# A change to a kernel

A Trainium2 kernel in raw Bass for eight cores. Each change is traced through the code before it is run; then its result is given, and at the end why.

## The inputs

From the reference program:

~~~python
kernel_name = 'mk_prb_d1_jaxref_4096_f13b20'
def setup_inputs(seed: int = 0):
    np.random.seed(seed)
    _w = jnp.asarray
    def _L0_attn_setup():
        import jax, jax.numpy as jnp
        import numpy as np
        B, S, D = (1, 2048, 4096)
        H = 32
        QL = 1536
        KVL = 512
        DN = 128
        DR = 64
        DV = 128
        BASE = 10000.0
        FACTOR = 40.0
        BFAST, BSLOW = (32.0, 1.0)
        OLD_CTX = 4096.0
        MSCALE = 1.0
        def _yarn_inv_freq():
            freqs = 1.0 / BASE ** (jnp.arange(0, DR, 2, dtype=jnp.float32) / DR)
            wavelengths = 2.0 * jnp.pi / freqs
            ramp = jnp.clip((wavelengths / OLD_CTX - BSLOW) / (BFAST - BSLOW), 0.0, 1.0)
            scale = 1.0 - ramp + ramp * FACTOR
            return (freqs / scale, MSCALE)
        def _apply_rope(x, inv_freq, mscale):
            seq = x.shape[-2]
            pos = jnp.arange(seq, dtype=jnp.float32)
            f = jnp.concatenate([pos[:, None] * inv_freq[None, :]] * 2, axis=-1)
            cos = jnp.cos(f) * mscale
            sin = jnp.sin(f) * mscale
            half = DR // 2
            x1, x2 = (x[..., :half], x[..., half:])
            c1, c2 = (cos[:, :half], cos[:, half:])
            s2 = sin[:, half:]
            return jnp.concatenate([x1 * c1 - x2 * s2, x1 * s2 + x2 * c2], axis=-1)
        key = jax.random.key(seed)
        ks = jax.random.split(key, 10)
        def glorot(k, shape):
            lim = np.sqrt(6.0 / (shape[0] + shape[1])).astype(np.float32)
            return jax.random.uniform(k, shape, jnp.float32, -lim, lim)
        return {'hidden_states': jax.random.normal(ks[0], (B, S, D), jnp.float32), 'w_q_down': glorot(ks[1], (D, QL)), 'w_q_up_nope': glorot(ks[2], (QL, H * DN)), 'w_q_up_rope': glorot(ks[3], (QL, H * DR)), 'w_kv_down': glorot(ks[4], (D, KVL)), 'w_k_rope': glorot(ks[5], (D, DR)), 'w_uk': glorot(ks[6], (H * DN, KVL)), 'w_uv': glorot(ks[7], (H * DV, KVL)), 'w_out': glorot(ks[8], (H * DV, D))}
    _L0_attn_in = _L0_attn_setup()
    def _L0_ffn_setup():
        import jax, jax.numpy as jnp
        import numpy as np
        BATCH, SEQ, D = (2, 2048, 4096)
        K, TOPK, RANK = (64, 16, 16)
        ALPHA = 32.0
        SCALING = ALPHA / RANK
        key = jax.random.key(seed)
        k1, k2, k3, k4 = jax.random.split(key, 4)
        x = jax.random.normal(k1, (BATCH, SEQ, D), dtype=jnp.float32)
        A = jax.random.normal(k2, (K, RANK, D), dtype=jnp.float32) * 0.02
        B = jax.random.normal(k3, (K, D, RANK), dtype=jnp.float32) * 0.02
        Wr = jax.random.normal(k4, (K, D), dtype=jnp.float32) * 0.02
        return {'x': x, 'A': A, 'B': B, 'Wr': Wr}
    _L0_ffn_in = _L0_ffn_setup()
    _d = {
        "L0_attn_hidden_states": _L0_attn_in["hidden_states"],
        "L0_attn_w_q_down": _L0_attn_in["w_q_down"],
        "L0_attn_w_q_up_nope": _L0_attn_in["w_q_up_nope"],
        "L0_attn_w_q_up_rope": _L0_attn_in["w_q_up_rope"],
        "L0_attn_w_kv_down": _L0_attn_in["w_kv_down"],
        "L0_attn_w_k_rope": _L0_attn_in["w_k_rope"],
        "L0_attn_w_uk": _L0_attn_in["w_uk"],
        "L0_attn_w_uv": _L0_attn_in["w_uv"],
        "L0_attn_w_out": _L0_attn_in["w_out"],
        "L0_ffn_A": _L0_ffn_in["A"],
        "L0_ffn_B": _L0_ffn_in["B"],
        "L0_ffn_Wr": _L0_ffn_in["Wr"],
    }
    _x0 = _d["L0_attn_hidden_states"]
    _d["L0_attn_hidden_states"] = jax.random.normal(jax.random.fold_in(jax.random.key(seed), 1), (2, 4096, 4096), dtype=_x0.dtype)
    del _x0
    return _d
~~~

## The kernel

This version passes the check below. Parts that the changes do not touch are left out, as marked.

~~~python
import math
from contextlib import ExitStack
import numpy as np
import ml_dtypes
import concourse.bass as bass
import concourse.mybir as mybir
from concourse.bass_utils import run_bass_kernel_spmd
BF16 = mybir.dt.bfloat16
F32 = mybir.dt.float32
ALU = mybir.AluOpType
ACT = mybir.ActivationFunctionType
AX = mybir.AxisListType.X
B_, S_, D_ = 2, 4096, 4096
H_, QL_, KVL_, DN_, DR_, DV_ = 32, 1536, 512, 128, 64, 128
NE_, RK_ = 64, 16
NTOK = 1024
SCALE = 1.0 / math.sqrt(float(DN_ + DR_))
NEG_BIG = -1.0e9
EPS = 1e-5
bf16 = ml_dtypes.bfloat16
def view3(t_ap, inner):
    n = t_ap.shape[1] // inner
    return t_ap.rearrange("p (c j) -> p c j", c=n)
def build_nc():
    nc = bass.Bass("TRN2", target_bir_lowering=False)
    def din(name, shape, dtype=F32):
        return nc.dram_tensor(name, list(shape), dtype, kind="ExternalInput").ap()
    XKV = din("xkv", (S_, D_))
    XOWN = din("xown", (NTOK, D_))
    WQD = din("wqd", (12, 128, 4096))
    WQN = din("wqn", (32, 128, 1536))
    WQR = din("wqr", (2, 128, 12288))
    WKVC = din("wkvc", (128, 32, 576))
    WUKT = din("wukT", (H_, 128, 512))
    WUVP = din("wuvP", (H_ // 2, 128, 1024))
    WOUT = din("wout", (32, 128, 4096))
    A2 = din("a2", (8, 128, 4096))
    B2 = din("b2", (8, 128, 4096))
    WRT = din("wrt", (128, 2048))
    C_IDB = din("c_idb", (128, 128), BF16)
    C_IDF = din("c_idf", (128, 128), F32)
    C_MASK = din("c_mask", (128, 512), BF16)
    COSQ = din("cosq", (NTOK, DR_))
    SINQ = din("sinq", (NTOK, DR_))
    COSK = din("cosk", (S_, DR_))
    SINK = din("sink", (S_, DR_))
    QNS = nc.dram_tensor("qnope_scr", [128, H_, NTOK], BF16, kind="Internal").ap()
    QRS = nc.dram_tensor("qrope_scr", [128, 16, NTOK], BF16, kind="Internal").ap()
    HGS = nc.dram_tensor("hg_scr", [128, 8, NTOK], BF16, kind="Internal").ap()
    ATS = nc.dram_tensor("attn_scr", [128, H_, NTOK], BF16, kind="Internal").ap()
    WKVCC = nc.dram_tensor("wkvc_c", [128, 18432], BF16, kind="Internal").ap()
    OUT = nc.dram_tensor("out_own", [NTOK, D_], F32, kind="ExternalOutput").ap()
    es = ExitStack()
    with es:
        def sem(name):
            return es.enter_context(nc.semaphore(name))
        def sbuf(name, shape, dtype):
            return es.enter_context(nc.sbuf_tensor(name, list(shape), dtype))
        idb = sbuf("idb", (128, 128), BF16)
        idf = sbuf("idf", (128, 128), F32)
        mask2 = sbuf("mask2", (128, 512), BF16)
        stats = sbuf("stats", (128, 48), F32)
        top16 = sbuf("top16", (128, 16), F32)
# ... lines 64 to 73 left out
        ST = {}
# ... lines 75 to 80 left out
        SB_BYTES = 204800
        big = sbuf("big", (128, SB_BYTES), mybir.dt.uint8)
        def at(name, shape, dtype, off):
            nbytes = int(np.prod(shape[1:])) * mybir.dt.size(dtype)
            assert off % 32 == 0 and off + nbytes <= SB_BYTES, (name, off, nbytes)
            return nc.alloc_sbuf_tensor_at(name, list(shape), dtype,
                                           offset=nc.lookup_mloc(big).addr + off)
        xnfmB = at("xnfmB", (128, 32768), BF16, 0)
# ... lines 89 to 116 left out
        ckvfm = at("ckvfm", (128, 16384), BF16, 96256)
        krp = at("krp", (128, 2048), BF16, 129024)
        kh = [at(f"kh{i}", (128, 4096), BF16, 8192 * i) for i in range(2)]
        vv = [at(f"vv{i}", (128, 8192), BF16, 16384 + 16384 * i) for i in range(2)]
        probs = [at(f"probs{i}", (128, 1024), BF16, 49152 + 2048 * i) for i in range(20)]
        qn = [at(f"qn{i}", (128, 1024), BF16, 90112 + 2048 * i) for i in range(2)]
        wukb = [at(f"wukb{i}", (128, 512), BF16, 94208 + 1024 * i) for i in range(2)]
        probsT = [at(f"probsT{i}", (128, 8192), BF16, 133120 + 16384 * i) for i in range(2)]
        qr = [at(f"qr{i}", (128, 1024), BF16, 165888 + 2048 * i) for i in range(2)]
        wuvb = [at(f"wuvb{i}", (128, 1024), BF16, 169984 + 2048 * i) for i in range(2)]
        attnstg = [at(f"attnstg{i}", (128, 1024), BF16, 174080 + 2048 * i) for i in range(2)]
# ... lines 128 to 132 left out
        ps = [es.enter_context(nc.psum_tensor(f"ps{i}", [128, 1024], F32))
              for i in range(4)]
        def bank(i):
            return ps[i // 2][:, (i % 2) * 512:(i % 2) * 512 + 512]
        def bankb(i):
            return ps[i // 2][:].bitcast(BF16)[:, (i % 2) * 1024:(i % 2) * 1024 + 1024]
        def pair(i):
            return ps[i][:]
        c_in = sem("c_in")
        stage = sem("stage")
# ... lines 143 to 176 left out
        def R(nm, slot):
            return ST[nm + ("Z" if slot else "")]
        def stage_end(e, k):
            e.drain().then_inc(stage, 1)
            e.wait_ge(stage, 5 * k)
# ... lines 182 to 187 left out
        groups = ([("cq", i) for i in range(12)] + [("rt", 0)]
                  + [("h", i) for i in range(8)] + [("qn", i) for i in range(32)])
        NG = len(groups)
        ev_v, ev_s, stg_n = [], [], []
        nv = ns = nst = 0
        for kind, i in groups:
            by_v = kind in ("rt", "h") or i % 2 == 0
            nv += by_v
            ns += not by_v
            ev_v.append(nv if by_v else None)
            ev_s.append(None if by_v else ns)
            stg_n.append(nst if kind in ("h", "qn") else None)
            nst += kind in ("h", "qn")
        head_units = []
        for p in (3, 2, 1, 0):
            for u in range(p + 1):
                for qt in (2 * p + 1, 2 * p):
                    head_units.append((p, qt, u, 2 * u, min(2, qt + 1 - 2 * u)))
        NU = len(head_units)
        NT = H_ * NU
# ... lines 208 to 210 left out
        n_first = len(jobs)
        job_at = {}
        K_AT = (0, 1, 2, 3, 5, 6, 7, 9)
        V_AT = (11, 12, 13, 14, 15, 16, 17, 18)
        for tick in range(NT + 11):
            h, j = divmod(tick, NU)
            job = None
            if j in (4, 8, 10) and h:
# ... lines 219 to 225 left out
            if job:
                job_at[tick] = len(jobs)
                jobs.append(job)
        BY_DVE = (4, 8, 10, 13, 19)
        job_tick = {n: t for t, n in job_at.items()}
        jv, js, ready = {}, {}, {}
        nv = ns = 0
        for n, job in enumerate(jobs):
            by_v = n % 2 == 0 if n < n_first else job_tick[n] % NU in BY_DVE
            if by_v:
                nv += 1
                jv[n] = nv
            else:
                ns += 1
                js[n] = ns
# ... lines 241 to 253 left out
        def sp_ln_load(e, st, ch, src):
            s = lnsem[st]
            sl = ch % 2
            if ch >= 2:
                e.wait_ge(s["xn"], ch - 1)
                e.wait_ge(s["sq"], ch - 1)
            e.dma_start(out=xbuf[sl][:, 0:2048], in_=src[:, 0:2048]).then_inc(s[f"x{sl}"], 16)
            e.dma_start(out=xbuf[sl][:, 2048:4096], in_=src[:, 2048:4096]).then_inc(s[f"x{sl}"], 16)
        def dve_ln_sum(e, st, ch):
            s = lnsem[st]
            sl = ch % 2
            e.wait_ge(s[f"x{sl}"], 32 * (ch // 2 + 1))
            e.drain()
            e.reduce_sum(R("xsum", sl), xbuf[sl][:, 0:2048], AX)
# ... lines 268 to 306 left out
        def act_ln_rstd(e, st, ch):
            s = lnsem[st]
            sl = ch % 2
            e.wait_ge(s["var"], ch + 1)
            if ch >= 2:
                e.wait_ge(s["xn"], ch - 1)
            e.drain()
            e.activation(R("lnv", sl), R("varv", sl), ACT.Ln)
            e.drain()
            e.activation(R("rstd", sl), R("lnv", sl), ACT.Exp,
                         scale=-0.5).then_inc(s["rstd"], 1)
        def pe_ln_trans(e, st, ch, banks):
            s = lnsem[st]
            nb = len(banks)
            e.wait_ge(s["xn"], ch + 1)
            for gi in range(4):
                bk = banks[gi % nb]
                done = ch * 2 + gi // 2 + 1 - nb // 2
                if done > 0:
                    e.wait_ge(s["tcv"] if gi % 2 == 0 else s["tcs"], done)
                for k in range(8):
                    dc = gi * 8 + k
                    t = e.transpose(bankb(bk)[:, k * 128:(k + 1) * 128],
                                    xn_tm[ch % 2][:, dc * 128:(dc + 1) * 128], idb[:])
                t.then_inc(s["tr"], 1)
        def dve_ln_copy(e, st, ch, banks, slab3, col):
            s = lnsem[st]
            for gi in (0, 2):
                e.wait_ge(s["tr"], 4 * ch + gi + 1)
                e.tensor_copy(slab3[:, gi * 8:(gi + 1) * 8, col:col + 128],
                              view3(bankb(banks[gi % len(banks)]), 128)).then_inc(s["tcv"], 1)
        def act_ln_copy(e, st, ch, banks, slab3, col):
            s = lnsem[st]
            for gi in (1, 3):
                e.wait_ge(s["tr"], 4 * ch + gi + 1)
                e.copy(slab3[:, gi * 8:(gi + 1) * 8, col:col + 128],
                       view3(bankb(banks[gi % len(banks)]), 128)).then_inc(s["tcs"], 1)
        OB = (4, 5, 6, 7)
        KBK = (6, 7)
        def pe_group(e, n):
# ... lines 347 to 349 left out
            if n >= 2:
                if ev_v[n - 2] is not None:
                    e.wait_ge(g_ev_v, ev_v[n - 2])
                else:
                    e.wait_ge(g_ev_s, ev_s[n - 2])
            nk = 12 if kind == "qn" else 32
            src = cq3 if kind == "qn" else xnfmB3
            wid = 64 if kind == "rt" else 128
            if (kind, i) == ("qn", 0):
                e.wait_ge(g_ev_s, 6)
            for dc in range(nk):
# ... lines 361 to 366 left out
        def pool_group_load(e, n):
# ... lines 368 to 375 left out
            elif kind == "h":
                e.dma_start(out=wbuf[sl][:], in_=A2[i]).then_inc(w_in[sl], 16)
            else:
                e.dma_start(out=wbuf[sl][:, 0:1536], in_=WQN[i]).then_inc(w_in[sl], 16)
        def dve_group_copy(e, n):
# ... lines 381 to 385 left out
            elif kind == "rt":
                e.tensor_copy(routf[:], pair(sl)[0:64, :]).then_inc(g_ev_v, 1)
            else:
                ss = stg_n[n] % 2
                if stg_n[n] >= 2:
                    e.wait_ge(stg_out[ss], 16 * (stg_n[n] // 2))
                if kind == "h":
                    e.wait_ge(gd_in, 16)
                    e.tensor_tensor(qn_stg[ss][:], pair(sl), gdup[:], ALU.mult).then_inc(g_ev_v, 1)
                else:
                    e.tensor_scalar(qn_stg[ss][:], pair(sl), SCALE, None, ALU.mult).then_inc(g_ev_v, 1)
        def act_group_copy(e, n):
            kind, i = groups[n]
            sl = n % 2
            e.wait_ge(g_mm, n + 1)
            if kind == "cq":
                e.copy(cq3[:, i, :], pair(sl)).then_inc(g_ev_s, 1)
            else:
                ss = stg_n[n] % 2
                if stg_n[n] >= 2:
                    e.wait_ge(stg_out[ss], 16 * (stg_n[n] // 2))
                e.mul(qn_stg[ss][:], pair(sl), SCALE).then_inc(g_ev_s, 1)
        def sp_group_store(e, n):
            kind, i = groups[n]
            ss = stg_n[n] % 2
            if ev_v[n] is not None:
                e.wait_ge(g_ev_v, ev_v[n])
            else:
                e.wait_ge(g_ev_s, ev_s[n])
            e.dma_start(out=(HGS if kind == "h" else QNS)[:, i, :],
                        in_=qn_stg[ss][:]).then_inc(stg_out[ss], 16)
        def pe_gate(e):
            e.wait_ge(g_ev_v, ev_v[12])
            for tc in range(8):
                if tc:
                    e.wait_ge(rt_v, 2 * tc)
                e.transpose(bank(4)[:, 0:64], routf[0:64, tc * 128:(tc + 1) * 128],
                            idf[0:64, 0:64]).then_inc(rt_tr, 1)
                e.wait_ge(rt_g, tc + 1)
                e.transpose(bank(5)[0:64, 0:128], rtm[:], idf[:]).then_inc(rt_tr, 1)
# ... lines 426 to 428 left out
                e.tensor_copy(rtm[:], bank(4)[:, 0:64])
                e.drain()
                e.max(top16[:, 0:8], rtm[:])
                e.drain()
                e.match_replace(gtmp[:], top16[:, 0:8], rtm[:], -3e38)
                e.drain()
                e.max(top16[:, 8:16], gtmp[:])
                e.drain()
                e.tensor_scalar(ST["negm16"], top16[:, 0:1], -1.0, None,
                                ALU.mult).then_inc(rt_v, 1)
                e.wait_ge(rt_s, tc + 1)
                e.reciprocal(ST["linv16"], ST["l16"])
                e.tensor_scalar(gtmp[:], rtm[:], top16[:, 15:16], None, ALU.is_ge)
                e.drain()
                e.tensor_scalar(ST["scl2"], ST["linv16"], 2.0, None, ALU.mult)
                e.tensor_mul(rtm[:], efb[:], gtmp[:])
                e.drain()
                e.tensor_scalar(rtm[:], rtm[:], ST["scl2"], None, ALU.mult).then_inc(rt_g, 1)
                e.wait_ge(rt_tr, 2 * tc + 2)
                e.tensor_copy(gdup[0:64, tc * 128:(tc + 1) * 128],
                              bank(5)[0:64, 0:128]).then_inc(rt_v, 1)
        def act_gate(e):
            for tc in range(8):
                e.wait_ge(rt_v, 2 * tc + 1)
                e.activation(top16e[:], top16[:], ACT.Exp, bias=ST["negm16"],
                             accum_out=ST["l16"])
                e.drain()
                e.activation(efb[:], rtm[:], ACT.Exp, bias=ST["negm16"]).then_inc(rt_s, 1)
        def pe_rope(e):
            e.wait_ge(wqr_in, 128)
            for tc in range(8):
                tsl = tc % 2
                for drt in range(4):
                    if tc:
                        e.wait_ge(rq_v, 4 * (tc - 1) + drt + 1)
                    for qc in range(12):
                        m = e.matmul(bank(drt), cq3[:, qc, tc * 128:(tc + 1) * 128],
                                     view3(wqrb[:], 2048)[:, qc, drt * 512:(drt + 1) * 512],
                                     start=(qc == 0), stop=(qc == 11))
                    m.then_inc(rq_mm, 1)
                for gi in range(4):
                    bk = 4 + gi % 2
                    e.wait_ge(rq_v, 4 * tc + gi + 1)
                    done = 2 * tc + gi // 2
                    if done:
                        e.wait_ge(rq_cv if gi % 2 == 0 else rq_cs, done)
                    for k in range(4):
                        fc = gi * 4 + k
                        t = e.transpose(bankb(bk)[:, k * 128:(k + 1) * 128],
                                        qro_tm[tsl][:, fc * 128:(fc + 1) * 128], idb[:])
                    t.then_inc(rq_tr, 1)
        def dve_rope(e):
            for tc in range(8):
                tsl = tc % 2
                e.wait_ge(rq_tab[tsl], 32 * (tc // 2 + 1))
                for drt in range(4):
                    e.wait_ge(rq_mm, 4 * tc + drt + 1)
                    if tc >= 2:
                        e.wait_ge(rq_tr, 4 * (tc - 1))
                    pb3 = view3(bank(drt), 64)
                    ct = ctab[tsl][:].unsqueeze(1).broadcast_to([128, 8, 64])
                    slo = stab[tsl][:, 0:32].unsqueeze(1).broadcast_to([128, 8, 32])
                    shi = stab[tsl][:, 32:64].unsqueeze(1).broadcast_to([128, 8, 32])
                    e.drain()
                    e.tensor_tensor(view3(tba[:], 64), pb3, ct, ALU.mult)
                    e.tensor_tensor(view3(tbb[:], 64)[:, :, 0:32], pb3[:, :, 32:64], slo, ALU.mult)
                    e.tensor_tensor(view3(tbb[:], 64)[:, :, 32:64], pb3[:, :, 0:32], shi, ALU.mult)
                    e.drain()
                    e.tensor_add(qro_tm[tsl][:, drt * 512:(drt + 1) * 512],
                                 tba[:], tbb[:]).then_inc(rq_v, 1)
                for gi in (0, 2):
                    k = 4 * tc + gi
                    e.wait_ge(rq_tr, k + 1)
                    if k >= 2:
                        e.wait_ge(rq_out[0], 16 * (k // 2))
                    e.tensor_copy(tr_stg[0][:], bankb(4)[:, 0:512]).then_inc(rq_cv, 1)
        def act_rope(e):
            for tc in range(8):
                for gi in (1, 3):
                    k = 4 * tc + gi
                    e.wait_ge(rq_tr, k + 1)
                    if k >= 2:
                        e.wait_ge(rq_out[1], 16 * (k // 2))
                    e.copy(tr_stg[1][:], bankb(5)[:, 0:512]).then_inc(rq_cs, 1)
        def sp_rope_tab(e, tc):
            tsl = tc % 2
            if tc >= 2:
                e.wait_ge(rq_v, 4 * (tc - 1))
            e.dma_start(out=ctab[tsl][:], in_=COSQ[tc * 128:(tc + 1) * 128, :]).then_inc(rq_tab[tsl], 16)
            e.dma_start(out=stab[tsl][:], in_=SINQ[tc * 128:(tc + 1) * 128, :]).then_inc(rq_tab[tsl], 16)
        def sp_rope(e):
            sp_rope_tab(e, 0)
            for tc in range(8):
                if tc < 7:
                    sp_rope_tab(e, tc + 1)
                for gi in range(4):
                    e.wait_ge(rq_cv if gi % 2 == 0 else rq_cs, 2 * tc + gi // 2 + 1)
                    e.dma_start(out=QRS[:, gi * 4:(gi + 1) * 4, tc * 128:(tc + 1) * 128],
                                in_=view3(tr_stg[gi % 2][:], 128)).then_inc(rq_out[gi % 2], 16)
        def pe_kv(e, t):
            if t == 0:
                e.wait_ge(wkv_in, 32)
            e.wait_ge(lnsem["k"]["tcv"], 4 * (t + 1))
            e.wait_ge(lnsem["k"]["tcs"], 4 * (t + 1))
            if t:
                e.wait_ge(kv_e0, t)
                e.wait_ge(kv_e1, t)
                e.wait_ge(kv_kr, t)
            for dc in range(32):
                for rc in range(4):
                    e.matmul(bank(rc)[:, 0:256],
                             view3(wkvcb[:], 576)[:, dc, rc * 128:(rc + 1) * 128],
                             slab3P[t % 2][:, dc, :], start=(dc == 0), stop=(dc == 31))
                m = e.matmul(bank(4)[0:64, 0:256], view3(wkvcb[:], 576)[:, dc, 512:576],
                             slab3P[t % 2][:, dc, :], start=(dc == 0), stop=(dc == 31))
            m.then_inc(kv_mm, 1)
        def pe_kv_kt(e, t):
            e.wait_ge(kv_kr, t + 1)
            if t:
                e.wait_ge(kv_krd, t)
            for i4 in range(2):
                m = e.transpose(bank(5)[:, i4 * 64:(i4 + 1) * 64],
                                krraw[0:64, i4 * 128:(i4 + 1) * 128], idf[0:64, 0:64])
            m.then_inc(kv_kt, 1)
        def pe_kv_back(e, t):
            e.wait_ge(kv_rope, t + 1)
            for i4 in range(2):
                m = e.transpose(bankb(5)[0:64, i4 * 128:(i4 + 1) * 128],
                                krtm2[t % 2][:, i4 * 64:(i4 + 1) * 64], idb[:])
            m.then_inc(kv_kb, 1)
        def dve_kv_post(e, t):
            tsl = t % 2
            e.wait_ge(kv_mm, t + 1)
            e.tensor_copy(ckvfm3[:, 0:2, t * 256:(t + 1) * 256],
                          view3(pair(0), 512)[:, :, 0:256]).then_inc(kv_e0, 1)
            e.wait_ge(kv_kt, t + 1)
            e.tensor_copy(krf32[:], bank(5)[:, 0:128]).then_inc(kv_krf, 1)
            e.wait_ge(kv_tab[tsl], 32 * (t // 2 + 1))
            if t >= 2:
                e.wait_ge(kv_kb, t - 1)
            for i4 in range(2):
                pbk = krf32[:, i4 * 64:(i4 + 1) * 64]
                ct = view3(ktabc[tsl][:, 0:128], 64)[:, i4, :]
                slo = view3(ktabs[tsl][:, 0:128], 64)[:, i4, 0:32]
                shi = view3(ktabs[tsl][:, 0:128], 64)[:, i4, 32:64]
                e.drain()
                e.tensor_tensor(krtA[:], pbk, ct, ALU.mult)
                e.tensor_tensor(krtB[:, 0:32], pbk[:, 32:64], slo, ALU.mult)
                e.tensor_tensor(krtB[:, 32:64], pbk[:, 0:32], shi, ALU.mult)
                e.drain()
                m = e.tensor_add(krtm2[tsl][:, i4 * 64:(i4 + 1) * 64], krtA[:], krtB[:])
            m.then_inc(kv_rope, 1)
        def act_kv_post(e, t):
            e.wait_ge(kv_mm, t + 1)
            e.copy(ckvfm3[:, 2:4, t * 256:(t + 1) * 256],
                   view3(pair(1), 512)[:, :, 0:256]).then_inc(kv_e1, 1)
            if t:
                e.wait_ge(kv_kt, t)
            e.copy(krraw[0:64, 0:256], bank(4)[0:64, 0:256]).then_inc(kv_kr, 1)
        def act_kv_back(e, t):
            e.wait_ge(kv_kb, t + 1)
            blk = t // 2
            dst = (krp if blk % 2 == 0 else krodd)[0:64, (blk // 2) * 512 + (t % 2) * 256:]
            e.copy(dst[:, 0:256], bankb(5)[0:64, 0:256]).then_inc(kv_krd, 1)
        def sp_kv_tab(e, t):
            tsl = t % 2
            if t >= 2:
                e.wait_ge(kv_rope, t - 1)
            e.dma_start(out=view3(ktabc[tsl][:, 0:128], 64),
                        in_=COSK[t * 256:(t + 1) * 256, :].rearrange("(i p) j -> p i j", p=128)
                        ).then_inc(kv_tab[tsl], 16)
            e.dma_start(out=view3(ktabs[tsl][:, 0:128], 64),
                        in_=SINK[t * 256:(t + 1) * 256, :].rearrange("(i p) j -> p i j", p=128)
                        ).then_inc(kv_tab[tsl], 16)
        def cols(t, K, n):
            s4 = K % 4
            return t[:, s4 * 8:(s4 + 1) * 8].rearrange("p (t u) -> p t u", t=2)[:, :, 0:n]
        def col(t, K, qt, u):
            c0 = (K % 4) * 8 + (qt % 2) * 4 + u
            return t[:, c0:c0 + 1]
        def two(t, K):
            return t[:, (K % 4) * 2:(K % 4) * 2 + 2]
        def spair(k):
            return ps[k % 3][:]
        def wait_copied(e, job):
            nv, ns = ready[job]
            if nv:
                e.wait_ge(a_evv, nv)
            if ns:
                e.wait_ge(a_evs, ns)
        def pe_unit(e, k):
            h, j = divmod(k, NU)
            p, qt, u, b0, nb = head_units[j]
            if j == 0:
                e.wait_ge(qn_in[h % 2], 48 * (h // 2 + 1))
            if qt == 7:
                wait_copied(e, ("K", h, b0 + nb - 1))
            if k >= 3:
                e.wait_ge(a_ex, k - 2)
            pp = spair(k)
            for b in range(nb):
                e.matmul(pp[:, b * 512:(b + 1) * 512], qn[h % 2][:, qt * 128:(qt + 1) * 128],
                         kh[h % 2][:, (b0 + b) * 512:(b0 + b + 1) * 512], start=True, stop=False)
            if b0 + nb == qt + 1:
                e.matmul(pp[:, (nb - 1) * 512:nb * 512], idb[:], mask2[:], start=False, stop=False)
            for b in range(nb):
                hb = 64 * b
                m = e.matmul(pp[:, b * 512:(b + 1) * 512],
                             qr[h % 2][hb:hb + 64, qt * 128:(qt + 1) * 128],
                             krp[hb:hb + 64, (b0 // 2) * 512:(b0 // 2 + 1) * 512],
                             start=False, stop=True)
            m.then_inc(a_sc, 1)
        def pe_job(e, n):
            kind, h, i = jobs[n]
            bk = bank(6 + n % 2)
            if n >= 2:
                if n - 2 in jv:
                    e.wait_ge(a_evv, jv[n - 2])
                else:
                    e.wait_ge(a_evs, js[n - 2])
            if kind == "K":
                if i == 0:
                    e.wait_ge(wuk_in[h % 2], 16 * (h // 2 + 1))
                for rc in range(4):
                    m = e.matmul(bk, wukb[h % 2][:, rc * 128:(rc + 1) * 128],
                                 ckvfm3[:, rc, i * 512:(i + 1) * 512],
                                 start=(rc == 0), stop=(rc == 3))
            elif kind == "V":
                if i == 0:
                    e.wait_ge(wuv_in[h % 2], 16 * (h // 2 + 1))
                for x in range(2):
                    t = 2 * i + x
                    for rc in range(4):
                        m = e.matmul(bk[:, x * 256:(x + 1) * 256],
                                     ckvfm3[:, rc, t * 128:(t + 1) * 128],
                                     wuvb[h % 2][:, rc * 256:(rc + 1) * 256],
                                     start=(rc == 0), stop=(rc == 3))
            else:
                K = 4 * h + pair_of[i]
                if i == 3:
                    wait_copied(e, ("V", h // 2, 15))
                e.wait_ge(pt_in[K % 2], 16 * pt_n[(h, i)])
                v3 = view3(vv[(h // 2) % 2][:], 256)
                p3 = view3(probsT[K % 2][:], 256)
                nt = 8 * i + 8
                for t in range(nt):
                    c0 = 0 if t < nt - 4 else 128
                    m = e.matmul(bk[:, c0:256], v3[:, t, (h % 2) * 128:(h % 2) * 128 + 128],
                                 p3[:, t, c0:256], start=(t == 0), stop=(t == nt - 1))
            m.then_inc(a_job, 1)
        def job_copy(e, n, by_v):
            kind, h, i = jobs[n]
            bk = bank(6 + n % 2)
            if kind == "K":
                dst = kh[h % 2][:, i * 512:(i + 1) * 512]
            elif kind == "V":
                dst = vv[h % 2][:, i * 512:(i + 1) * 512]
            else:
                dst = attnstg[h % 2][:, i * 256:(i + 1) * 256]
                bk = bk[:, 0:256]
                if i == 3 and h >= 2:
                    e.wait_ge(at_out[h % 2], 16 * (h // 2))
            e.wait_ge(a_job, n + 1)
            if by_v:
                e.tensor_copy(dst, bk).then_inc(a_evv, 1)
            else:
                e.copy(dst, bk).then_inc(a_evs, 1)
        def pe_attention(e):
            for n in range(n_first):
                pe_job(e, n)
            for tick in range(NT + 11):
                if tick < NT:
                    pe_unit(e, tick)
                if tick in job_at:
                    pe_job(e, job_at[tick])
        def dve_unit(e, k):
            h, j = divmod(k, NU)
            p, qt, u, b0, nb = head_units[j]
            K = 4 * h + pair_of[p]
            pp = spair(k)[:, 0:512 * nb]
            e.wait_ge(a_sc, k + 1)
            e.reduce_max(col(nm, K, qt, u), pp, AX, negate=True).then_inc(a_mx, 1)
        def dve_pair_min(e, K, p):
            n = p + 1
            e.drain()
            e.tensor_reduce(two(nmin, K), cols(nm, K, n), AX, ALU.min)
            e.drain()
            e.tensor_tensor(cols(dfm, K, n), cols(nm, K, n),
                            two(nmin, K).unsqueeze(2).broadcast_to([128, 2, n]),
                            ALU.subtract).then_inc(a_st, 1)
        def dve_pair_scale(e, K, p):
            n = p + 1
            h = K // 4
            if p == 0:
                e.wait_ge(a_ex, (h + 1) * NU)
                e.reciprocal(cols(gsc, K, 1), cols(lg, K, 1))
            else:
                e.wait_ge(a_fx, 3 * h + pair_of[p] + 1)
                e.tensor_tensor(cols(flg, K, n), cols(fac, K, n), cols(lg, K, n), ALU.mult)
                e.drain()
                e.tensor_reduce(two(lsum, K), cols(flg, K, n), AX, ALU.add)
                e.drain()
                e.reciprocal(two(linv, K), two(lsum, K))
                e.drain()
                e.tensor_tensor(cols(gsc, K, n), cols(fac, K, n),
                                two(linv, K).unsqueeze(2).broadcast_to([128, 2, n]),
                                ALU.mult)
        def dve_probs_scale(e, k):
            h, j = divmod(k, NU)
            p, qt, u, b0, nb = head_units[j]
            K = 4 * h + pair_of[p]
            if u == 0 and qt % 2 == 1:
                e.drain()
            e.tensor_scalar(probs[j][:, 0:512 * nb], probs[j][:, 0:512 * nb],
                            col(gsc, K, qt, u), None, ALU.mult).then_inc(a_ps, 1)
        def dve_attention(e):
            for n in range(n_first):
                if n in jv:
                    job_copy(e, n, True)
            for tick in range(NT + 12):
                h, j = divmod(tick, NU)
                if tick < NT:
                    dve_unit(e, tick)
                    if j in pair_end and pair_end[j]:
                        dve_pair_min(e, 4 * h + pair_of[pair_end[j]], pair_end[j])
                hb, jb = divmod(tick - 1, NU)
                if 0 <= tick - 1 < NT and jb in pair_end:
                    dve_pair_scale(e, 4 * hb + pair_of[pair_end[jb]], pair_end[jb])
                if tick >= 9 and tick - 9 < NT:
                    dve_probs_scale(e, tick - 9)
                if tick - 1 in job_at and job_at[tick - 1] in jv:
                    job_copy(e, job_at[tick - 1], True)
        def act_attention(e):
            for n in range(n_first):
                if n in js:
                    job_copy(e, n, False)
            for tick in range(NT + 12):
                if tick - 1 in job_at and job_at[tick - 1] in js:
                    job_copy(e, job_at[tick - 1], False)
                if tick >= NT:
                    continue
                h, j = divmod(tick, NU)
                p, qt, u, b0, nb = head_units[j]
                K = 4 * h + pair_of[p]
                if u == 0 and qt % 2 == 1 and h:
                    e.wait_ge(pt_in[K % 2], 16 * pt_n[(h - 1, p)])
                e.wait_ge(a_mx, tick + 1)
                e.activation(probs[j][:, 0:512 * nb], spair(tick)[:, 0:512 * nb], ACT.Exp,
                             bias=col(nm, K, qt, u),
                             accum_out=col(lg, K, qt, u)).then_inc(a_ex, 1)
                if j in pair_end and pair_end[j]:
                    e.wait_ge(a_st, 3 * h + pair_of[p] + 1)
                    e.activation(cols(fac, K, p + 1), cols(dfm, K, p + 1), ACT.Exp,
                                 scale=-1.0).then_inc(a_fx, 1)
        def pool_attention(e):
            for i in range(2):
                e.dma_start(out=wukb[i][:], in_=WUKT[i]).then_inc(wuk_in[i], 16)
                e.dma_start(out=wuvb[i][:], in_=WUVP[i]).then_inc(wuv_in[i], 16)
            for h in range(H_):
                if h + 2 < H_:
                    e.wait_ge(a_job, job_no[("K", h, 7)] + 1)
                    e.dma_start(out=wukb[h % 2][:], in_=WUKT[h + 2]).then_inc(wuk_in[h % 2], 16)
                    if h % 2 == 0 and h // 2 + 2 < H_ // 2:
                        hp = h // 2
                        e.wait_ge(a_job, job_no[("V", hp, 15)] + 1)
                        e.dma_start(out=wuvb[hp % 2][:], in_=WUVP[hp + 2]).then_inc(wuv_in[hp % 2], 16)
        def sp_head_load(e, h):
            s = h % 2
            if h >= 2:
                e.wait_ge(a_sc, (h - 1) * NU)
            r0 = 64 * (h % 2)
            e.dma_start(out=qn[s][:], in_=QNS[:, h, :]).then_inc(qn_in[s], 16)
            for hb in (0, 64):
                e.dma_start(out=qr[s][hb:hb + 64, :],
                            in_=QRS[r0:r0 + 64, h // 2, :]).then_inc(qn_in[s], 16)
        def sp_head_out(e, h):
            wait_copied(e, ("P", h, 0))
            e.dma_start(out=ATS[:, h, :], in_=attnstg[h % 2][:]).then_inc(at_out[h % 2], 16)
        def sp_attention(e):
            sp_head_load(e, 0)
            for k in range(NT):
                h, j = divmod(k, NU)
                p, qt, u, b0, nb = head_units[j]
                K = 4 * h + pair_of[p]
                if j == 0 and h + 1 < H_:
                    sp_head_load(e, h + 1)
                if u == 0 and qt % 2 == 1 and K >= 2:
                    h2, p2 = divmod(K - 2, 4)
                    e.wait_ge(a_job, job_no[("P", h2, 3 - p2)] + 1)
                e.wait_ge(a_ps, k + 1)
                e.dma_start_transpose(
                    out=view3(probsT[K % 2][:], 256)[:, 8 * u:8 * u + 4 * nb,
                                                     (qt % 2) * 128:(qt % 2) * 128 + 128],
                    in_=probs[j][:, 0:512 * nb]).then_inc(pt_in[K % 2], 16)
                if j == 7 and h:
                    sp_head_out(e, h - 1)
            sp_head_out(e, H_ - 1)
            e.wait_ge(at_out[0], 256)
            e.wait_ge(at_out[1], 256)
        def pool_out(e):
            for s in range(8):
                for c in range(5):
                    q = 5 * s + c
                    if q >= 8:
                        sd, cd = divmod(q - 8, 5)
                        if cd == 4:
                            e.wait_ge(u_mm, 8 * (sd + 1))
                        else:
                            e.wait_ge(u_ch, 4 * sd + cd + 1)
                    e.dma_start(out=wob[q % 8][:],
                                in_=WOUT[4 * s + c] if c < 4 else B2[s]).then_inc(wo_in[q % 8], 16)
        def pe_out(e):
            for s in range(8):
                for c in range(5):
                    q = 5 * s + c
                    if s == 0:
                        if c < 4:
                            e.wait_ge(cat_in[c], 16)
                        else:
                            e.wait_ge(hg_in, 16)
                    e.wait_ge(wo_in[q % 8], 16 * (q // 8 + 1))
                    for t in range(8):
                        if c == 0 and s:
                            e.wait_ge(u_add, 8 * (s - 1) + t + 1)
                        for i in range(8):
                            src = attn3[:, 8 * c + i, :] if c < 4 else hg3[:, i, :]
                            m = e.matmul(bank(t), src[:, t * 128:(t + 1) * 128],
                                         wob[q % 8][:, i * 512:(i + 1) * 512],
                                         start=(c == 0 and i == 0), stop=(c == 4 and i == 7))
                        if c == 4:
                            m.then_inc(u_mm, 1)
                    if c < 4:
                        m.then_inc(u_ch, 1)
        def dve_out(e):
            for n in range(64):
                s, t = divmod(n, 8)
                e.wait_ge(xd_in[n % 4], 16 * (n // 4 + 1))
                if n >= 4:
                    e.wait_ge(u_out[n % 4], 16 * (n // 4))
                e.wait_ge(u_mm, n + 1)
                e.tensor_tensor(outbf[n % 4][:], bank(t), xdb[n % 4][:], ALU.add).then_inc(u_add, 1)
        def sp_out_load(e, n):
            s, t = divmod(n, 8)
            if n >= 4:
                e.wait_ge(u_add, n - 3)
            e.dma_start(out=xdb[n % 4][:], in_=XOWN[t * 128:(t + 1) * 128,
                                                    s * 512:(s + 1) * 512]).then_inc(xd_in[n % 4], 16)
        def sp_out(e):
            for c in range(4):
                e.dma_start(out=attn3[:, 8 * c:8 * c + 8, :],
                            in_=ATS[:, 8 * c:8 * c + 8, :]).then_inc(cat_in[c], 16)
            e.dma_start(out=hg3, in_=HGS[:, :, :]).then_inc(hg_in, 16)
            for n in range(4):
                sp_out_load(e, n)
            for n in range(64):
                s, t = divmod(n, 8)
                e.wait_ge(u_add, n + 1)
                e.dma_start(out=OUT[t * 128:(t + 1) * 128, s * 512:(s + 1) * 512],
                            in_=outbf[n % 4][:]).then_inc(u_out[n % 4], 16)
                if n + 4 < 64:
                    sp_out_load(e, n + 4)
            for i in range(4):
                e.wait_ge(u_out[i], 256)
        with nc.Block() as blk:
            @blk.tensor
            def _(e):
                e.wait_ge(c_in, 48)
                for ch in range(8):
                    pe_ln_trans(e, "o", ch, OB)
                e.wait_ge(lnsem["o"]["tcv"], 16)
                e.wait_ge(lnsem["o"]["tcs"], 16)
                for n in range(NG):
                    pe_group(e, n)
                    if groups[n][0] == "rt":
                        pe_gate(e)
# ... lines 904 to 989 left out
            def _(e):
                for n in range(NG):
                    pool_group_load(e, n)
                    kind, i = groups[n]
                    if kind == "qn" and i % 4 == 3:
                        j = i // 4
                        if j == 0:
# ... lines 997 to 1008 left out
            def _(e):
                e.dma_start(out=idb[:], in_=C_IDB[:]).then_inc(c_in, 16)
                e.dma_start(out=idf[:], in_=C_IDF[:]).then_inc(c_in, 16)
                e.dma_start(out=mask2[:], in_=C_MASK[:]).then_inc(c_in, 16)
                for ch in range(8):
                    sp_ln_load(e, "o", ch, XOWN[ch * 128:(ch + 1) * 128, :])
                e.wait_ge(rt_v, 16)
                e.dma_start(out=gdup[64:128, :], in_=gdup[0:64, :]).then_inc(gd_in, 16)
                for n in range(NG):
                    if groups[n][0] in ("h", "qn"):
                        sp_group_store(e, n)
                sp_rope(e)
# ... lines 1021 to 1033 left out
                e.wait_ge(kv_krd, 16)
                e.dma_start(out=krp[64:128, :], in_=krodd[:]).then_inc(kd_in, 16)
                e.wait_ge(kd_in, 16)
                stage_end(e, 2)
                sp_attention(e)
                stage_end(e, 3)
                sp_out(e)
    return nc
def _host_tables():
    DRh = DR_ // 2
# ... lines 1044 to 1054 left out
    sin_signed[:, :DRh] = -sin[:, :DRh]
    return cos, sin_signed
def _core_rows(c):
    g = c % 4
    return np.concatenate([np.arange((4 * d + g) * 128, (4 * d + g) * 128 + 128)
                           for d in range(8)])
def kernel(L0_attn_hidden_states, L0_attn_w_q_down, L0_attn_w_q_up_nope,
# ... lines 1062 to 1096 left out
    cos, sin_s = _host_tables()
    idb = np.eye(128, dtype=bf16)
    idf = np.eye(128, dtype=np.float32)
    nc = build_nc()
    in_maps = []
    for c in range(8):
# ... lines 1103 to 1107 left out
        in_maps.append({
# ... lines 1109 to 1112 left out
            "a2": A2, "b2": B2, "wrt": wrt,
            "c_idb": idb, "c_idf": idf, "c_mask": np.ascontiguousarray(mask.astype(bf16)),
            "cosq": np.ascontiguousarray((cos[rows] * SCALE).astype(np.float32)),
            "sinq": np.ascontiguousarray((sin_s[rows] * SCALE).astype(np.float32)),
# ... lines 1117 to 1121 left out
    for c in range(8):
        out[c // 4, _core_rows(c), :] = res.results[c]["out_own"]
    return out
~~~

## The check

Each version is built for the chip and then run in the instruction-level simulator with its race detector on. The run must end, and the outputs must be finite and agree with the reference within bounds. A version can fail by a data race, a semaphore race, a deadlock, NaN or inf, wrong values, a read of memory that it has not written, or a refusal by the build. The simulator fills memory that was never written with NaN and refuses most reads of bytes that still belong to an earlier tile.

## Change 1, to the kernel above

~~~diff
--- before.py
+++ after.py
@@ -626,17 +626,31 @@
             if k >= 3:
                 e.wait_ge(a_ex, k - 2)
             pp = spair(k)
-            for b in range(nb):
-                e.matmul(pp[:, b * 512:(b + 1) * 512], qn[h % 2][:, qt * 128:(qt + 1) * 128],
-                         kh[h % 2][:, (b0 + b) * 512:(b0 + b + 1) * 512], start=True, stop=False)
-            if b0 + nb == qt + 1:
-                e.matmul(pp[:, (nb - 1) * 512:nb * 512], idb[:], mask2[:], start=False, stop=False)
-            for b in range(nb):
-                hb = 64 * b
-                m = e.matmul(pp[:, b * 512:(b + 1) * 512],
-                             qr[h % 2][hb:hb + 64, qt * 128:(qt + 1) * 128],
-                             krp[hb:hb + 64, (b0 // 2) * 512:(b0 // 2 + 1) * 512],
-                             start=False, stop=True)
+            def nope():
+                for b in range(nb):
+                    m = e.matmul(pp[:, b * 512:(b + 1) * 512], qn[h % 2][:, qt * 128:(qt + 1) * 128],
+                                 kh[h % 2][:, (b0 + b) * 512:(b0 + b + 1) * 512],
+                                 start=(k % 2 == 0), stop=(k % 2 == 1))
+                return m
+            def masked():
+                if b0 + nb == qt + 1:
+                    e.matmul(pp[:, (nb - 1) * 512:nb * 512], idb[:], mask2[:], start=False, stop=False)
+            def rope():
+                for b in range(nb):
+                    hb = 64 * b
+                    m = e.matmul(pp[:, b * 512:(b + 1) * 512],
+                                 qr[h % 2][hb:hb + 64, qt * 128:(qt + 1) * 128],
+                                 krp[hb:hb + 64, (b0 // 2) * 512:(b0 // 2 + 1) * 512],
+                                 start=(k % 2 == 1), stop=(k % 2 == 0))
+                return m
+            if k % 2 == 0:
+                nope()
+                masked()
+                m = rope()
+            else:
+                rope()
+                masked()
+                m = nope()
             m.then_inc(a_sc, 1)
         def pe_job(e, n):
             kind, h, i = jobs[n]
@@ -696,11 +710,13 @@
         def pe_attention(e):
             for n in range(n_first):
                 pe_job(e, n)
-            for tick in range(NT + 11):
+            for tick in range(NT + 12):
                 if tick < NT:
                     pe_unit(e, tick)
-                if tick in job_at:
-                    pe_job(e, job_at[tick])
+                if tick % 2:
+                    for tj in (tick - 1, tick):
+                        if tj in job_at:
+                            pe_job(e, job_at[tj])
         def dve_unit(e, k):
             h, j = divmod(k, NU)
             p, qt, u, b0, nb = head_units[j]
~~~

### Trace

1. Inventory.
   - Hunk 1, `pe_unit`: the score matmuls are split into `nope()`, `masked()` and `rope()`. Even `k` keeps the order nope, mask, rope. Odd `k` runs rope, mask, nope, with start and stop swapped by `k % 2`. It touches `ps[k % 3]` (banks 0 to 5), `qn`, `kh`, `qr`, `krp`, `idb`, `mask2` and `a_sc`.
   - Hunk 2, `pe_attention`: the loop runs to `NT + 12`. Jobs are issued only on odd ticks, first the job of `tick - 1`, then that of `tick`. It touches banks 6 and 7, `a_job`, and every consumer of a job.

2. Counts. `head_units` gives 8, 6, 4 and 2 units for p = 3, 2, 1, 0, so NU = 20 and NT = 640. NU is even, so the parity of `k` is the parity of `j`. Each even `j` has qt = 2p+1 and each odd `j` has qt = 2p.

3. Do the flags of an odd unit build a correct sum? At k = 1: p = 3, qt = 6, u = 0, b0 = 0, nb = 2. Rope b = 0 has start=True into bank 2 (`ps[1]`, first half), and rope b = 1 has start=True into bank 3. The PSUM page of the Trainium skill says that a first matmul clears the bits of its own 2 KiB bank on the quadrants written and then overwrites. The two starts hit different banks, so neither clears the other's bits. Nope b = 0 and b = 1 follow with start=False and add over the same 128 partitions and 512 columns. Stop is True on nope, and that is the last write of each bank. The sum is complete.

4. The odd unit with a mask: k = 7, p = 3, qt = 6, u = 3, b0 = 6, nb = min(2, 1) = 1. `b0 + nb == qt + 1` is 7 == 7. Rope starts bank 2, the mask adds to columns 0:512 with start=False, and nope adds and stops. For nb = 2 the mask goes to the second bank, which rope has already started. In even units `start=(k % 2 == 0)` on nope gives the old sequence exactly.

5. Does moving the mask before nope lose precision? Masked entries hold about -1e9 either way, and their exponentials vanish. Unmasked entries get 0 from the mask, so only the order of two fp32 sums changes. No value fault follows.

6. Could row tiles collide in a bank? Rope b = 1 uses rows 64 to 127 and bank 3, while rope b = 0 uses rows 0 to 63 and bank 2. These are different banks. The mask and nope use all 128 rows, which overlap either row tile, so they are not a concurrent disjoint row tile. At the edge from k = 0 (ending in rope to `ps[0]`) to k = 1 (starting with rope to `ps[1]`), the banks also differ. Reuse of `ps[0]` by k = 3 stands behind `e.wait_ge(a_ex, k - 2)`, which is ACT's exponential of unit 0; ACT's own wait `e.wait_ge(a_mx, tick + 1)` puts DVE's reduction before it.

7. Does `a_sc` still mean the unit is finished? For odd `k` the returned `m` is nope's last matmul, the last instruction issued. The TensorE page says matmuls start and complete in program order, so the increment covers rope and mask too. `sp_head_load` waits `a_sc >= (h - 1) * NU` before refilling `qn` and `qr`; unit 19 is odd, and its final nope is covered. Operand readiness is unchanged: the waits on `qn_in` and `wait_copied` stay above the closures, and `krp` was completed before stage 2.

8. Does every job still get issued, and in order? Tick 1 issues jobs of ticks 0 and 1, tick 3 those of 2 and 3, and tick 651 those of 650 and 651. `job_at` was filled over `range(NT + 11)`, so its largest possible tick is 650, which tick 651 covers. Ticks rise within each pair, so the job numbers `n` rise as before and `a_job >= n + 1` keeps its meaning.

9. Can a consumer block the PE now that an even job T comes after unit T+1? ACT at tick T+1 first copies job T if it owns it, which needs the PE past unit T+1. That unit waits `a_ex >= T - 1`, reached after ACT tick T-2, so it is already met. DVE at tick T+1 runs `dve_unit(T+1)`, which needs only unit T+1, then copies job T. No cycle appears.

10. Inside a pair, does job T+1 wait on something later? It waits on the copy of job n-2. With jobs on T-1, T and T+1, that is job T-1, copied at DVE or ACT tick T, which needs units only through T. Job T waits for a copy from about tick T-1. Neither depends on the copy of job T. If a tick holds no job, the wait reaches an older copy. The next unit T+2 waits `a_ex >= T`, which is ACT tick T-1.

11. The middle trip with P jobs: ticks j = 4, 8 and 10 move to the slots after units 5, 9 and 11. The lines that build those jobs are partly left out. `pe_job` for P waits `pt_in`; delaying it only gives the transposes more time. In reverse, SP waits `a_job` for pair K-2 before refilling `probsT`. Does that stop ACT? ACT at j = 8 of head h waits for pair p = 2 of head h-1, whose SP wait is on p = 0 of head h-2, issued about j = 10 of head h-1. At j = 18 the wait covers p = 0 of head h-1, whose slot needs the p = 2 job, now issued after unit 5. Both are well before.

12. Buffer reuse with the later jobs. A P job deferred from tick 10 shares a trip with the V job of tick 11 but precedes it, so reads of `vv` still complete before that V copy, which waits on a later `a_job`. `wukb` and `wuvb` refills wait on `a_job` of the reading job. For `kh`, copies wait `a_job`, behind all earlier units. `pe_unit` waits on K copies by number, at qt = 7, so a late copy delays it rather than racing.

13. Bank 6 or 7 hazards: bank `6 + n % 2` is rewritten only after the copy of n-2, by `a_evv` or `a_evs`. Two jobs back to back use opposite banks. This closes.

14. The tail: after tick 639 `pe_unit` is skipped. DVE and ACT loop to tick 651, where they copy job 650, and the PE issues it at its own tick 651. `sp_head_out(e, H_ - 1)` waits for that copy and is satisfied.

15. Weighing. The riskiest new access is the odd unit's nope accumulation onto a rope-started bank, closed by rope's `start=(k % 2 == 1)` over the same full bank. The riskiest schedule change is ACT's copy of an even job at tick T+1, closed by unit T+1 needing only `a_ex >= T - 1`. No fault is left standing, so the forecast is a pass, with some doubt for the hidden job-building lines.

Verdict before the run: it passes the check (chance of passing: 92 in 100).

### Result

The version passed the check. It also gave the right result on a Trainium2 chip.

## Why change 1 passed

A near version deadlocked:

~~~text
DeadlockException: Deadlock detected!
simulate(): machine quiescent with 5 timeline(s) still parked — deadlock:
  Core 0: DVE is stuck at I-25361 (EventSemaphore, just before kernel.py:707): a_job (Sem162) is 639 and must be >= 640. Everything found on this core that adds to it has run; PE I-17211 (Matmult, kernel.py:690) is the last in program order.
  Core 0: ACT is stuck at I-29121 (EventSemaphore, just after kernel.py:792): stage (Sem101) is 13 and must be >= 15. DVE I-25363 (Drain, just after kernel.py:707) would add 1, but comes 2 instructions after I-25361, where DVE is stuck; 1 more instruction would add to it.
[cut]
~~~

From that version to this one:

~~~diff
--- before.py
+++ after.py
@@ -711,5 +711,5 @@
             for n in range(n_first):
                 pe_job(e, n)
-            for tick in range(NT + 11):
+            for tick in range(NT + 12):
                 if tick < NT:
                     pe_unit(e, tick)
~~~

The easiest place to break is the last trip of `pe_attention`. The new loop issues jobs only when `tick % 2` is true, so an even tick's job is issued one trip later. `job_at` is filled over `range(NT + 11)`. With NT = 640 the last tick is 650, which is even and has j = 10, a job slot. Its job therefore needs trip 651, and `for tick in range(NT + 12):` supplies it.

The near version differs only in that line. With `range(NT + 11)` the PE stops at tick 650, where `if tick % 2:` is false, so the last job is never issued. Its message matches: `a_job` is 639 and must be >= 640, and everything that adds to it has run. The jobs number 256 K, 256 V and 128 P, 640 in all. DVE waits in `job_copy`, because j = 10 is in `BY_DVE`. ACT waits on `stage`, 13 of 15: DVE's drain comes after its stuck wait, and the message counts one more instruction that would add the other missing count.

In the kernel before the change, `if tick in job_at:` issued job 650 on trip 650, so `NT + 11` was enough there. The deciding rule comes from the code: a loop that defers work by one trip needs one more trip when the work of its last trip is deferred.

The swapped score order also holds: on odd units rope starts each bank and nope adds over the same columns, as the skill page on PSUM describes. That a chip would hang on the near version was not run.

The trace in hindsight. Step 8 decided it: it found the largest job tick, 650, and the trip 651 that issues it; step 14 followed it to the consumers. Step 4 is false in "For nb = 2 the mask goes to the second bank, which rope has already started": an odd unit has qt = 2p, so its masked unit has u = p and nb = 1 only; with nb = 2 the mask occurs in even units, where nope starts. Step 14 is false in "DVE and ACT loop to tick 651, where they copy job 650": DVE alone copies it, since j = 10 is in `BY_DVE`. Step 11 rested on left-out lines for which pair each P slot holds. The pass settles that doubt for the simulator, and the chip run gave the right result.

To carry over. When a loop is changed to issue work one trip later in batches, compare the last trip that now issues work with the last index that produces it, and with the count its consumers wait for.
